# Transformer of ternary and fp4 feed-forwards with softmax and gated linear attention

A Trainium2 kernel in raw Bass, and a series of changes to it. Each change is traced through the code, then its result is given.

The activations stay in the SBUF tile `x`, and six sublayers named in `KINDS` update it in turn: ternary feed-forward, softmax attention, ternary, fp4, gated linear attention, fp4. Each compute engine has its own instruction stream that walks the sublayers, and counting semaphores order the streams; `past(n, key)` gives the count that the earlier sublayers leave behind. A feed-forward runs FC = 8 steps: TensorE fills banks 4 to 7 (4 and 5 for fp4), ScalarE applies Silu or Gelu, VectorE splits the result into `hh` and `hl`, and a second loop adds the down projection to `x`. Softmax attention loops over B = 4 batches with 16 pipelined steps each. The linear sublayer loops over NK = 16 heads of four units, while the sync engine reloads `w_in` and `w_out` for each head.

## The inputs

The reference program's inputs, by name, type and shape:

~~~text
L0_attn_x: float32 [4, 256, 256]
L0_attn_Wq: float32 [256, 256]
L0_attn_Wk: float32 [256, 256]
L0_attn_Wv: float32 [256, 256]
L0_attn_Wo: float32 [256, 256]
L0_ffn_W_up: float32 [1024, 256]
L0_ffn_W_gate: float32 [1024, 256]
L0_ffn_W_down: float32 [256, 1024]
L1_attn_W_qkv: float32 [8192, 256]
L1_attn_W_z: float32 [4096, 256]
L1_attn_W_b: float32 [32, 256]
L1_attn_W_a: float32 [32, 256]
L1_attn_W_out: float32 [256, 4096]
L1_attn_conv_w: float32 [8192, 4]
L1_attn_dt_bias: float32 [32]
L1_attn_A_log: float32 [32]
L1_attn_norm_w: float32 [128]
L1_ffn_up_kernel: float32 [256, 1024]
L1_ffn_up_bias: float32 [1024]
L1_ffn_down_kernel: float32 [1024, 256]
L1_ffn_down_bias: float32 [256]
~~~

## The kernel

This version passes the check below. Parts that the changes do not touch are left out, as marked.

~~~python
from contextlib import ExitStack
import numpy as np
import concourse.bass as bass
from concourse import mybir
ALU = mybir.AluOpType
ACT = mybir.ActivationFunctionType
F32 = mybir.dt.float32
F16 = mybir.dt.float16
BF16 = mybir.dt.bfloat16
I32 = mybir.dt.int32
AX_X = mybir.AxisListType.X
P = 128
B, T, D = 4, 256, 256
N = B * T
NT = N // P
DC = D // P
HALF = 512
F = 1024
FC = F // P
LN_EPS = 1e-5
H0, DH0 = 16, 16
NK, NV, DK = 16, 32, 128
TAPS = 4
NORM_EPS = 1e-6
LEVELS = 7
BLOCK4 = 32
def host_constants():
    r = np.arange(P)
    p, c = r[:, None], r[None, :]
    out = [p == c, p <= c, p > c, p < c]
    out.append(((p % 2 == 0) & (c == p + 1)) | (p == c))
    for level in range(1, LEVELS):
        s = 2 ** level
        out.append(((p // (2 * s) == c // (2 * s)) & (p // s % 2 == 1) & (c // s % 2 == 0)) | (p == c))
    return np.concatenate([m.astype(np.float32) for m in out], axis=1)
N_CONST = 4 + LEVELS
def host_causal():
    t = np.arange(T)
    m = (t[None, :] <= t[:, None]).astype(np.float32)
    return np.ascontiguousarray(m.reshape(2, P, T).transpose(1, 0, 2).reshape(P, 2 * T))
def build(nc, io, out, stop=99):
    ctx = ExitStack()
    with ctx:
        def sb(name, shape, dt=F32):
            return ctx.enter_context(nc.sbuf_tensor(name, shape, dt))
        def sem(name):
            return ctx.enter_context(nc.semaphore(name))
        bank = [ctx.enter_context(nc.psum_tensor(f"bank{i}", [P, 512], F32)) for i in range(8)]
# ... lines 49 to 64 left out
        stage = [arena[:, i * 2 * F:(i + 1) * 2 * F] for i in range(3)]
        tern = [sb(f"tern{i}", [P, 2 * F], BF16) for i in range(3)]
        absum = sb("absum", [P, 4])
        coef = sb("coef", [P, 16])
        act_s = xn[:, 0:NT // 2, :].rearrange("p (a t) d -> p a (t d)", a=2)
        hid = xn[:, NT // 2:NT, :].rearrange("p (a t) d -> p a (t d)", a=2)
        hh = sb("hh", [P, FC, N], F16)
        hl = sb("hl", [P, FC, N], F16)
        fp4 = [sb(f"fp4_{i}", [P, 2 * F], BF16) for i in range(2)]
        raw4 = arena[:, 3 * 2 * F:4 * 2 * F]
        mag4 = arena[:, 4 * 2 * F:5 * 2 * F]
        cnt4 = arena[:, 5 * 2 * F:6 * 2 * F]
        cmp4 = arena[:, 6 * 2 * F:7 * 2 * F]
        cod4 = [sb(f"cod4_{i}", [P, 2 * F], BF16) for i in range(2)]
        blk4 = sb("blk4", [P, 2 * F // BLOCK4])
        half4 = sb("half4", [P, 2 * F // BLOCK4])
        inv4 = sb("inv4", [P, 2 * F // BLOCK4])
        upb = sb("upb", [P, FC])
        bias_e = sb("bias_e", [P, 1])
        downb = sb("downb", [P, D])
        wqkv = sb("wqkv", [P, 3, DC, D])
        wo0 = sb("wo0", [P, DC, D])
        causal = sb("causal", [P, 2, T])
        parity = sb("parity", [P, 2])
        qpar = sb("qpar", [P, 2, DC, T])
        kT0 = sb("kT0", [P, DC, T])
        vT0 = sb("vT0", [P, DC, T])
        v0 = sb("v0", [P, 2, H0, DH0 + 1])
        sm = sb("sm", [P, 2, 2, T])
        smax = sb("smax", [P, 2, 2])
        nmax = sb("nmax", [P, 2, 2])
        prob = sb("prob", [P, 2, 2, T])
        probT = sb("probT", [P, 2, 4, P])
        den = sb("den", [P, 2, H0])
        o0 = sb("o0", [P, 2, D])
        oT0 = sb("oT0", [P, 2, DC, P])
        w_in = sb("w_in", [P, (4 + 2) * DC * P + 4 * TAPS])
# ... lines 102 to 109 left out
        GB, GG, GE, GN, GD = range(5)
        hs = [sb(f"hs{i}", [P, 5, 2, 2]) for i in range(2)]
        def placer(space, words):
            used = [0]
            def place(name, shape):
                size = int(np.prod(shape[1:]))
                view = space[:, used[0]:used[0] + size]
# ... lines 117 to 202 left out
        KINDS = ["ternary", "softmax", "ternary", "fp4", "linear", "fp4"]
        norm = {"stats": NT, "aggr": NT, "eps": 2, "rstd": 2, "xn": NT, "xnT_turned": 2 * DC, "xh": 2 * DC}
        ff = norm | {"xl": 2 * DC, "hid": 2 * FC, "hh": 2 * FC, "hl": 2 * FC, "down": NT, "x_done": NT}
        GIVES = {"ternary": ff | {"up": 4 * FC, "act": 2 * FC}, "fp4": ff | {"up": 2 * FC, "bias": 1, "bias_e": FC},
                 "softmax": norm | {"x_done": NT}, "linear": norm}
        shared = {k: sem(k) for k in (*ff, "up", "act", "bias", "bias_e")}
        SOFTMAX = ("proj", "projected", "v_turned", "v", "scores", "masked", "nmax", "prob", "prob_turned",
                   "probT_act", "probT_dve", "pv", "recip", "o", "o_turned", "oT", "out_proj")
        LINEAR = ("ba", "gate", "zw0", "sums", "esum", "heads",
# ... lines 212 to 217 left out
        S = [shared | own.get(kind, {}) for kind in KINDS]
        def past(n, key):
            return sum(GIVES[kind].get(key, 0) for kind in KINDS[:n])
        def x_final(eng, n, tiles):
            if n == 0:
                eng.wait_ge(s_x, 16)
            elif KINDS[n - 1] == "linear":
                eng.wait_ge(S[n - 1]["x"], 4 * (NK - 1) + (tiles + 1) // 2)
            else:
                eng.wait_ge(S[n - 1]["x_done"], past(n - 1, "x_done") + tiles)
        G = NT // 2
        def norm_vector(dve, n):
            s = S[n]
            exact = KINDS[n] in ("softmax", "linear")
            for g in range(2):
# ... lines 233 to 235 left out
                for t in range(g * G, g * G + G):
                    dve.wait_ge(s["stats"], past(n, "stats") + t + 1)
                    dve.bn_aggr(mv[:, t, :], stats[:, t, :]).then_inc(s["aggr"], 1)
            for g in range(2):
                dve.wait_ge(s["rstd"], past(n, "rstd") + g + 1)
                for t in range(g * G, g * G + G):
                    dve.tensor_scalar(xn[:, t, :], x[:, t, :], mv[:, t, 0:1], rstd[:, t:t + 1],
                                      ALU.subtract, ALU.mult).then_inc(s["xn"], 1)
            if not exact:
                for i in range(2 * DC):
                    g, c = divmod(i, DC)
                    dve.wait_ge(s["xh"], past(n, "xh") + i + 1)
                    dve.tensor_tensor(xl[:, c, g * HALF:(g + 1) * HALF], bank[i][:, :],
                                      xh[:, c, g * HALF:(g + 1) * HALF], ALU.subtract).then_inc(s["xl"], 1)
        def norm_gpsimd(pool, n):
            s = S[n]
            for g in range(2):
                pool.wait_ge(s["aggr"], past(n, "aggr") + (g + 1) * G)
                pool.tensor_scalar(rstd[:, g * G:g * G + G], mv[:, g * G:g * G + G, 1], LN_EPS, None,
                                   ALU.add).then_inc(s["eps"], 1)
                pool.wait_ge(s["eps"], past(n, "eps") + g + 1)
                pool.tensor_tensor(rstd[:, g * G:g * G + G], rstd[:, g * G:g * G + G],
                                   power[:, 0:1].to_broadcast([P, G]), ALU.pow).then_inc(s["rstd"], 1)
        def norm_tensor(pe, n):
# ... lines 260 to 262 left out
            for g in range(2):
                pe.wait_ge(s["xn"], past(n, "xn") + (g + 1) * G)
                for c in range(DC):
                    for t in range(G):
# ... lines 267 to 269 left out
        def norm_scalar(act, n):
            s = S[n]
            exact = KINDS[n] in ("softmax", "linear")
            for i in range(2 * DC):
                g, c = divmod(i, DC)
                act.wait_ge(s["xnT_turned"], past(n, "xnT_turned") + i + 1)
                dst = xnT if exact else xh
                act.activation(dst[:, c, g * HALF:(g + 1) * HALF], bank[i][:, :], ACT.Copy).then_inc(s["xh"], 1)
        def loop(eng, count, body):
            body(0)
            with eng.Fori(1, count) as i:
                body(i)
        def ff_weights(n):
            return (tern_up, tern_gate, tern_down) if KINDS[n] == "ternary" else (fp4_up, None, fp4_down)
        def ff_tensor(pe, n):
# ... lines 285 to 288 left out
            else:
                pe.wait_ge(s_f4, 8)
            pe.wait_ge(s["xl"], past(n, "xl") + 2 * DC)
            def step(e):
                for half in range(2):
                    if type(e) is not int:
                        pe.wait_ge(s["hid"], past(n, "hid") + 2 * e + half - 1)
                    for w, ps in ((up, bank[4 + half]), (gate, bank[6 + half])):
                        if w is None:
                            continue
                        for k in range(DC):
                            for part in (xh, xl):
                                mm = pe.matmul(ps[:, :], w[:, k, bass.ds(e * P, P)],
                                               part[:, k, half * HALF:(half + 1) * HALF],
                                               start=(k == 0 and part is xh), stop=(k == DC - 1 and part is xl))
                        mm.then_inc(s["up"], 1)
            loop(pe, FC, step)
            pe.wait_ge(s["hl"], past(n, "hl") + 2 * FC)
            def tile(tp):
                for j in range(2):
                    if type(tp) is not int:
                        pe.wait_ge(s["x_done"], past(n, "x_done") + 2 * tp + j - 1)
                    for e in range(FC):
                        for part in (hh, hl):
                            mm = pe.matmul(bank[j][:, 0:D], part[:, e, bass.ds(tp * 2 * P + j * P, P)],
                                           down[:, e, :], start=(e == 0 and part is hh),
                                           stop=(e == FC - 1 and part is hl))
                    mm.then_inc(s["down"], 1)
            loop(pe, NT // 2, tile)
        def ff_scalar(act, n):
            s = S[n]
            if KINDS[n] == "ternary":
                act.wait_ge(s_cf, 4)
            else:
                act.wait_ge(s_b4, 32)
            def step(e):
                for half in range(2):
                    if type(e) is not int:
                        act.wait_ge(s["hl"], past(n, "hl") + 2 * e + half - 1)
                    if KINDS[n] == "ternary":
                        act.wait_ge(s["up"], past(n, "up") + 4 * e + 2 * half + 1)
                        act.activation(act_s[:, half, :], bank[4 + half][:, :], ACT.Silu,
                                       scale=coef[:, 0:1]).then_inc(s["act"], 1)
                    else:
                        act.wait_ge(s["bias_e"], past(n, "bias_e") + e + 1)
                        act.wait_ge(s["up"], past(n, "up") + 2 * e + half + 1)
                        act.activation(act_s[:, half, :], bank[4 + half][:, :], ACT.Gelu_apprx_tanh,
                                       bias=bias_e[:, :]).then_inc(s["hid"], 1)
            loop(act, FC, step)
        def ff_vector(dve, n):
            s = S[n]
            if KINDS[n] == "fp4":
                dve.wait_ge(s_b4, 32)
            def step(e):
                if KINDS[n] == "fp4":
                    dve.wait_ge(s["hid"], past(n, "hid") + 2 * e)
                    dve.tensor_scalar(bias_e[:, :], upb[:, bass.ds(e, 1)], 1.0, None,
                                      ALU.mult).then_inc(s["bias_e"], 1)
                for half in range(2):
                    k = 2 * e + half
                    cols = slice(half * HALF, (half + 1) * HALF)
                    if KINDS[n] == "ternary":
                        dve.wait_ge(s["act"], past(n, "act") + k + 1)
                        dve.wait_ge(s["up"], past(n, "up") + 2 * k + 2)
                        h = hid[:, half, :]
                        dve.scalar_tensor_tensor(h, bank[6 + half][:, :], coef[:, 1:2], act_s[:, half, :],
                                                 ALU.mult, ALU.mult).then_inc(s["hid"], 1)
                    else:
                        h = act_s[:, half, :]
                    dve.wait_ge(s["hid"], past(n, "hid") + k + 1)
                    hi = hh[:, bass.ds(e, 1), cols].squeeze(1)
                    lo = hl[:, bass.ds(e, 1), cols].squeeze(1)
                    dve.tensor_copy(hi, h).then_inc(s["hh"], 1)
                    dve.wait_ge(s["hh"], past(n, "hh") + k + 1)
                    dve.tensor_tensor(lo, h, hi, ALU.subtract).then_inc(s["hl"], 1)
            loop(dve, FC, step)
            if KINDS[n] == "fp4":
                dve.wait_ge(s["bias"], past(n, "bias") + 1)
            def tile(tp):
                for j in range(2):
                    dve.wait_ge(s["down"], past(n, "down") + 2 * tp + j + 1)
                    xt = x[:, bass.ds(2 * tp + j, 1), :].squeeze(1)
                    scale = coef[:, 2:3] if KINDS[n] == "ternary" else 0.5
                    dve.scalar_tensor_tensor(xt, bank[j][:, 0:D], scale, xt,
                                             ALU.mult, ALU.add).then_inc(s["x_done"], 1)
            loop(dve, NT // 2, tile)
        def ff_gpsimd(pool, n):
            s = S[n]
            if KINDS[n] != "fp4":
                return
            pool.wait_ge(s_b4, 32)
            pool.wait_ge(s["xn"], past(n, "xn") + NT)
            if n == 3:
                pool.tensor_scalar(downb[:, :], downb[:, :], 0.5, None, ALU.mult).then_inc(s_g4, 1)
                pool.wait_ge(s_g4, FP4_POOL + 1)
            pool.tensor_tensor(x[:, :, :], x[:, :, :], downb[:, :].unsqueeze(1).to_broadcast([P, NT, D]),
                               ALU.add).then_inc(s["bias"], 1)
        STEPS = 2 * H0 // 2
        def heads_of(m):
            tt, pair = divmod(m, H0 // 2)
            c, r = divmod(pair, H0 // 4)
            return tt, 2 * pair, c, slice(32 * r, 32 * r + 32)
        def softmax_tensor(pe, n):
            s = S[n]
            pe.wait_ge(s_w0, 80)
            pe.wait_ge(s["xh"], past(n, "xh") + 2 * DC)
            def batch(b):
                later = type(b) is not int
                if later:
                    pe.wait_ge(s["o"], 2 * b)
                    pe.wait_ge(s["x_done"], past(n, "x_done") + 2 * b)
                for w in range(3):
                    for c in range(DC):
                        for k in range(DC):
                            mm = pe.matmul(bank[w][:, c * T:(c + 1) * T], wqkv[:, w, k, c * P:(c + 1) * P],
                                           xnT[:, k, bass.ds(b * T, T)], start=(k == 0), stop=(k == DC - 1))
                    mm.then_inc(s["proj"], 1)
                pe.wait_ge(s["projected"], 4 * b + 4)
                for sb_ in range(2):
# ... lines 408 to 411 left out
                def scores(m):
                    tt, h, c, rows = heads_of(m)
                    if later or m >= 2:
                        pe.wait_ge(s["masked"], 32 * b + 2 * m - 2)
                    for j in range(2):
                        mm = pe.matmul(bank[4 + m % 2][:, j * T:(j + 1) * T],
# ... lines 418 to 420 left out
                def turn(m):
                    pe.wait_ge(s["prob"], 32 * b + 2 * m + 2)
                    if later or m >= 2:
                        pe.wait_ge(s["probT_act" if m % 2 else "probT_dve"], 8 * b + m // 2)
                    for j in range(2):
                        for k in range(2):
# ... lines 427 to 429 left out
                def weigh(m):
                    tt, h, c, rows = heads_of(m)
                    if m == 0:
                        pe.wait_ge(s["v"], b + 1)
                    pe.wait_ge(s["probT_act" if m % 2 else "probT_dve"], 8 * b + m // 2 + 1)
                    for j in range(2):
                        for k in range(2):
# ... lines 437 to 440 left out
                def tail(tt):
# ... lines 442 to 446 left out
                    if tt:
                        pe.wait_ge(s["x_done"], past(n, "x_done") + 2 * b + 1)
                    for k in range(DC):
                        mm = pe.matmul(bank[3][:, 0:D], oT0[:, tt, k, :], wo0[:, k, :],
# ... lines 451 to 463 left out
        def softmax_scalar(act, n):
            s = S[n]
            act.wait_ge(s_par, 16)
            def batch(b):
                later = type(b) is not int
                act.wait_ge(s["proj"], 3 * b + 1)
                for j in range(2):
                    act.activation(qpar[:, j, :, :], bank[0][:, :].rearrange("p (c t) -> p c t", c=DC), ACT.Copy,
                                   scale=parity[:, j:j + 1]).then_inc(s["projected"], 1)
                for w, dst in ((1, kT0), (2, vT0)):
                    act.wait_ge(s["proj"], 3 * b + w + 1)
                    act.activation(dst[:, :, :], bank[w][:, :].rearrange("p (c t) -> p c t", c=DC),
                                   ACT.Copy).then_inc(s["projected"], 1)
                for m in range(STEPS + 1):
                    if m < STEPS:
                        act.wait_ge(s["nmax"], 16 * b + m + 1)
                        if later or m >= 2:
                            act.wait_ge(s["prob_turned"], 16 * b + m - 1)
                        for j in range(2):
                            act.activation(prob[:, m % 2, j, :], sm[:, m % 2, j, :], ACT.Exp,
                                           bias=nmax[:, m % 2, j:j + 1]).then_inc(s["prob"], 1)
                    k = m - 1
                    if k >= 0 and k % 2:
                        act.wait_ge(s["prob_turned"], 16 * b + k + 1)
                        if later or k >= 2:
                            act.wait_ge(s["pv"], 16 * b + k - 1)
                        act.activation(probT[:, 1, :, :], bank[7][:, :].rearrange("p (a t) -> p a t", a=4),
                                       ACT.Copy).then_inc(s["probT_act"], 1)
                    if m == 11:
                        turned(act, b, 0)
                turned(act, b, 1)
            def turned(act, b, tt):
                act.wait_ge(s["o_turned"], 2 * b + tt + 1)
                act.activation(oT0[:, tt, :, :], bank[2][:, 0:D].rearrange("p (c t) -> p c t", c=DC),
                               ACT.Copy).then_inc(s["oT"], 1)
            loop(act, B, batch)
        def softmax_vector(dve, n):
            s = S[n]
            dve.wait_ge(s_w0, 80)
            def batch(b):
                later = type(b) is not int
                dve.wait_ge(s["v_turned"], b + 1)
                if not later:
                    dve.wait_ge(s_v1, 1)
                for m in range(STEPS + 1):
                    if m < STEPS:
                        dve.wait_ge(s["scores"], 16 * b + m + 1)
                        if later or m >= 2:
                            dve.wait_ge(s["prob"], 32 * b + 2 * m - 2)
                    if m:
                        dve.wait_ge(s["masked"], 32 * b + 2 * m)
                        dve.tensor_scalar(nmax[:, (m - 1) % 2, :], smax[:, (m - 1) % 2, :], -1.0, None,
                                          ALU.mult).then_inc(s["nmax"], 1)
                    else:
                        dve.tensor_copy(v0[:, :, :, 0:DH0].rearrange("p k h d -> p (k h) d"),
                                        bank[3][:, :].rearrange("p (a d) -> p a d", d=DH0)).then_inc(s["v"], 1)
                    if m < STEPS:
                        for j in range(2):
                            dve.tensor_tensor_reduce(out=sm[:, m % 2, j, :], in0=bank[4 + m % 2][:, j * T:(j + 1) * T],
                                                     in1=causal[:, m // 8, :], scale=1.0 / T ** 0.5, scalar=-3.0e38,
                                                     op0=ALU.mult, op1=ALU.max,
                                                     accum_out=smax[:, m % 2, j:j + 1]).then_inc(s["masked"], 1)
                    k = m - 1
                    if k >= 0 and k % 2 == 0:
                        dve.wait_ge(s["prob_turned"], 16 * b + k + 1)
                        if later or k >= 2:
                            dve.wait_ge(s["pv"], 16 * b + k - 1)
                        dve.tensor_copy(probT[:, 0, :, :], bank[6][:, :].rearrange("p (a t) -> p a t", a=4))\
                            .then_inc(s["probT_dve"], 1)
                    if m == 11:
                        normal(dve, b, 0)
                    if m == 13:
                        add(dve, b, 0)
                normal(dve, b, 1)
                add(dve, b, 1)
            def normal(dve, b, tt):
                dve.wait_ge(s["pv"], 16 * b + 8 * tt + 8)
                pv = bank[tt][:, 0:H0 * 17].rearrange("p (h d) -> p h d", h=H0)
                dve.reciprocal(den[:, tt, :], pv[:, :, DH0]).then_inc(s["recip"], 1)
                dve.wait_ge(s["recip"], 2 * b + tt + 1)
                dve.tensor_tensor(o0[:, tt, :].rearrange("p (h d) -> p h d", h=H0), pv[:, :, 0:DH0],
                                  den[:, tt, :].unsqueeze(2).to_broadcast([P, H0, DH0]), ALU.mult)\
                    .then_inc(s["o"], 1)
            def add(dve, b, tt):
                dve.wait_ge(s["out_proj"], 2 * b + tt + 1)
                xt = x[:, bass.ds(2 * b + tt, 1), :].squeeze(1)
                dve.tensor_tensor(xt, xt, bank[3][:, 0:D], ALU.add).then_inc(s["x_done"], 1)
            loop(dve, B, batch)
        UNITS = NK * B
        def linear(n):
            s = S[n]
            class Front:
                def __init__(self, kh, b):
                    self.kh, self.b, self.p, self.u = kh, b, b % 2, 4 * kh + b
                def proj(self, pe):
                    u, b = self.u, self.b
                    pe.wait_ge(s_win, 16 * self.kh + 16)
                    pe.wait_ge(s["nv"], 2 * u)
                    pe.wait_ge(s["zg"], u)
                    for pair in range(2):
                        for j in range(2):
                            for k in range(DC):
                                mm = pe.matmul(bank[pair][:, j * T:(j + 1) * T],
                                               w_mix[:, k, (2 * pair + j) * P:(2 * pair + j + 1) * P],
                                               xnT[:, k, b * T:(b + 1) * T], start=(k == 0), stop=(k == DC - 1))
                        mm.then_inc(s["proj"], 1)
                def decays(self, pe):
                    u = self.u
                    pe.wait_ge(s["att"], 2 * u)
                    pe.wait_ge(s["dr"], 4 * u + 4)
                    pe.matmul(bank[2][:, :], after, dr[:, :, :], start=True, stop=True).then_inc(s["d"], 1)
                def kturn(self, pe):
                    u, m = self.u, mix[self.p]
                    pe.wait_ge(s["mix"], u + 1)
                    pe.wait_ge(s["ktok"], u)
                    pe.wait_ge(s["ssc"], u)
# ... lines 580 to 612 left out
                def taps(self, act):
                    u = self.u
                    act.wait_ge(s["mix"], u)
                    for c in range(4):
                        act.wait_ge(s["proj"], 2 * u + c // 2 + 1)
                        act.activation(cv[:, c, :], bank[c // 2][:, c % 2 * T:(c % 2 + 1) * T], ACT.Copy,
                                       scale=w_tap[:, c, TAPS - 1:TAPS]).then_inc(s["tap"], 1)
                def decay(self, act):
                    u = self.u
# ... lines 622 to 625 left out
                def tanh(self, act):
                    act.wait_ge(s["conv"], 12 * self.u + 12)
                    act.activation(th[:, :, :], cv[:, :, :], ACT.Tanh, scale=0.5).then_inc(s["tanh"], 1)
                def ktoken(self, act):
                    act.wait_ge(s["kturn"], self.u + 1)
                    act.wait_ge(s["ssq"], self.u + 1)
                    act.activation(ktok[self.p][:, :, :], bank[3][:, 0:256].rearrange("p (t c) -> p t c", t=2),
                                   ACT.Copy).then_inc(s["ktok"], 1)
                def vtoken(self, act):
                    u, p = self.u, self.p
# ... lines 636 to 641 left out
                def tanhz(self, act):
                    u = self.u
                    act.wait_ge(s["z"], u + 1)
                    act.wait_ge(s["zg"], u)
                    act.activation(thz[:, :], bank[1][:, :], ACT.Tanh, scale=0.5).then_inc(s["tanhz"], 1)
# ... lines 647 to 665 left out
                def silu(self, dve):
                    u = self.u
                    dve.wait_ge(s["tanh"], u + 1)
                    dve.scalar_tensor_tensor(mix[self.p][:, :, :], th[:, :, :], 1.0, cv[:, :, :],
                                             ALU.add, ALU.mult).then_inc(s["mix"], 1)
                def clamp(self, dve):
                    u, p = self.u, self.p
                    dve.wait_ge(s["ktok"], u + 1)
                    dve.wait_ge(s["ssq"], u + 1)
                    dve.tensor_scalar(ssc[p][:, :], bank[3][:, 256:260], 4e-24, None, ALU.max).then_inc(s["ssc"], 1)
# ... lines 676 to 692 left out
                def gatez(self, dve):
                    dve.wait_ge(s["tanhz"], self.u + 1)
                    dve.scalar_tensor_tensor(zg[self.p][:, :, :].rearrange("p t c -> p (t c)"), thz[:, :], 1.0,
                                             bank[1][:, :], ALU.add, ALU.mult).then_inc(s["zg"], 1)
# ... lines 697 to 748 left out
                def __init__(self, kh, b):
                    self.kh, self.b, self.p, self.u = kh, b, b % 2, 4 * kh + b
# ... lines 751 to 804 left out
                def new_state(self, pe):
                    u = self.u
                    pe.wait_ge(s["vs"], 2 * u + 2)
                    pe.matmul(bank[6][:, 0:256], ktok[self.p][:, 0, :], vs[:, :, :], start=True, stop=True)\
                        .then_inc(s["s"], 1)
# ... lines 810 to 842 left out
                def keep_state(self, act):
                    act.wait_ge(s["s"], self.u + 1)
                    act.activation(state[:, :, :], bank[6][:, 0:256].rearrange("p (h c) -> p h c", h=2),
                                   ACT.Copy).then_inc(s["state"], 1)
# ... lines 847 to 863 left out
                def keep_onT(self, act):
                    act.wait_ge(s["oturn"], self.u + 1)
                    act.activation(onT[:, :, :, :].rearrange("p t h i -> p (t h i)"), bank[6][:, :],
                                   ACT.Copy).then_inc(s["onT"], 1)
# ... lines 868 to 1017 left out
            def units(eng, unit):
                first = Front(0, 0)
                first.is_later = False
                unit(eng, first, None)
                def head(kh, last):
                    for b in range(B):
                        f = None
                        if b < B - 1:
                            f = Front(kh, b + 1)
                        elif not last:
                            f = Front(kh + 1, 0)
                        if f:
                            f.is_later = True
                        unit(eng, f, Back(kh, b))
                with eng.Fori(0, NK - 1) as kh:
                    head(kh, False)
                head(NK - 1, True)
            return {"tensor": tensor_unit, "scalar": scalar_unit, "vector": vector_unit,
                    "gpsimd": gpsimd_unit}, units
        def linear_tensor(pe, n):
            s = S[n]
            pe.wait_ge(s_gw, 64)
            pe.wait_ge(s["xh"], past(n, "xh") + 2 * DC)
            for t in range(NT):
                for k in range(DC):
# ... lines 1043 to 1051 left out
        def linear_scalar(act, n):
# ... lines 1053 to 1056 left out
            act.wait_ge(s["ba"], 1)
            act.activation(gate["b"][:, :, :], ba[:, :, 0, :], ACT.Tanh, scale=0.5).then_inc(s["esum"], 1)
            act.wait_ge(s["gate"], 2)
            act.activation(gate["exp"][:, :, :], gate["abs"][:, :, :], ACT.Exp, scale=-1.0).then_inc(s["esum"], 1)
            act.wait_ge(s["esum"], 3)
            act.activation(gate["log"][:, :, :], gate["exp"][:, :, :], ACT.Ln, bias=1.0).then_inc(s["esum"], 1)
            act.wait_ge(s["sums"], 1)
            for j, name in enumerate(("abs", "exp")):
# ... lines 1065 to 1071 left out
            def across(tile):
                return tile[:, :].unsqueeze(1).to_broadcast([P, NT, NV])
            def by_head(name):
                return gate[name][:, :, :].rearrange("p t (k h) -> p k t h", k=NK)
# ... lines 1076 to 1098 left out
            dve.tensor_copy(heads[:, :, GD, :, :], by_head("exp")).then_inc(s["heads"], 1)
            dve.wait_ge(s["heads"], 4)
            dve.tensor_scalar(heads[:, :, GN, :, :].rearrange("p k t h -> p k (t h)"),
                              heads[:, :, GE, :, :].rearrange("p k t h -> p k (t h)"), -1.0, None,
                              ALU.mult).then_inc(s["heads"], 1)
            dve.wait_ge(s["heads"], 5)
            order, units = linear(n)
            units(dve, order["vector"])
        def linear_gpsimd(pool, n):
            s = S[n]
            pool.wait_ge(s_gw, 64)
            pool.tensor_scalar(normw[:, :], normw[:, :], 0.5, None, ALU.mult).then_inc(s["zw0"], 1)
            pool.wait_ge(s["zw0"], 1)
            pool.wait_ge(s_c, 16)
            order, units = linear(n)
            units(pool, order["gpsimd"])
        def linear_loads(sp, n):
            s = S[n]
            sizes = [P * w_in.shape[1], P * 2 * D]
            def part(name, start, size):
                flat = io[name].rearrange("k p c -> (k p c)")
                return flat[bass.ds(start, size)].rearrange("(p c) -> p c", p=P)
            w_out_flat = w_out[:, :, :].rearrange("p h d -> p (h d)")
            sp.dma_start(w_in[:, :], part("w_in", 0, sizes[0])).then_inc(s_win, 16)
            sp.dma_start(w_out_flat, part("w_out", 0, sizes[1])).then_inc(s_wout, 16)
            with sp.Fori(1, NK) as kh:
                sp.wait_ge(s["mix"], kh * B)
                sp.wait_ge(s["z"], kh * B)
                sp.dma_start(w_in[:, :], part("w_in", kh * sizes[0], sizes[0])).then_inc(s_win, 16)
                sp.wait_ge(s["op"], kh * B)
                sp.dma_start(w_out_flat, part("w_out", kh * sizes[1], sizes[1])).then_inc(s_wout, 16)
        FP4_POOL = 2 * 18
        @block.sync
        def _(sp):
            sp.dma_start(x[:, :, :], io["x"].rearrange("(t p) d -> p t d", p=P)).then_inc(s_x, 16)
            for i, name in enumerate(("w_up", "w_gate")):
                sp.dma_start(stage[i].rearrange("p (k e) -> p k e", k=DC),
                             io[name].rearrange("(k p) e -> p k e", p=P)).then_inc(s_w[i], 16)
            sp.dma_start(stage[2].rearrange("p (e d) -> p e d", e=FC),
                         io["w_down"].rearrange("(e p) d -> p e d", p=P)).then_inc(s_w[2], 16)
            for w, name in enumerate(("wq", "wk", "wv")):
                sp.dma_start(wqkv[:, w, :, :], io[name].rearrange("(k p) e -> p k e", p=P)).then_inc(s_w0, 16)
            sp.dma_start(wo0[:, :, :], io["wo"].rearrange("(k p) e -> p k e", p=P)).then_inc(s_w0, 16)
            sp.dma_start(causal[:, :, :], io["causal"].rearrange("p (a t) -> p a t", a=2)).then_inc(s_w0, 16)
            sp.dma_start(parity[:, :], io["parity"]).then_inc(s_par, 16)
            sp.dma_start(w_ba[:, :, :], io["w_ba"].rearrange("(k p) c -> p k c", p=P)).then_inc(s_gw, 16)
            for name, dst in (("dt", dtb), ("alog", alog), ("normw", normw)):
                sp.dma_start(dst[:, :], io[name].rearrange("(a d) -> a d", a=1).to_broadcast(list(dst.shape)))\
                    .then_inc(s_gw, 16)
            if stop > 4:
                linear_loads(sp, 4)
            x_final(sp, stop, NT)
            sp.dma_start(out.rearrange("(t p) d -> p t d", p=P), x[:, :, :]).then_inc(s_out, 16)
            sp.wait_ge(s_out, 16)
        @block.gpsimd
        def _(pool):
            def step(k):
                pool.wait_ge(s_g4, k)
            def fp4_codes(m):
                base = m * (FP4_POOL // 2)
                pool.wait_ge(s_q4, m + 1)
                shape = [P, 2 * F // BLOCK4, BLOCK4]
                def blocks(t):
                    return t.rearrange("p (b k) -> p b k", k=BLOCK4)
                pool.tensor_tensor(blocks(mag4), blocks(mag4), inv4[:, :].unsqueeze(2).to_broadcast(shape),
                                   ALU.mult).then_inc(s_g4, 1)
                step(base + 1)
                pool.tensor_scalar(cnt4, mag4, 0.25, None, ALU.is_ge).then_inc(s_g4, 1)
                k = base + 2
                for middle, units in ((0.75, 1.0), (1.25, 1.0), (1.75, 1.0), (2.5, 2.0), (3.5, 2.0), (5.0, 4.0)):
                    pool.tensor_scalar(cmp4, mag4, middle, units, ALU.is_ge, ALU.mult)\
                        .then_inc(s_g4, 1)
                    step(k + 1)
                    pool.tensor_tensor(cnt4, cnt4, cmp4, ALU.add).then_inc(s_g4, 1)
                    step(k + 2)
                    k += 2
                pool.tensor_scalar(cmp4, raw4, 0.0, 2.0, ALU.is_ge, ALU.mult).then_inc(s_g4, 1)
                step(k + 1)
                pool.tensor_scalar(cmp4, cmp4, -1.0, None, ALU.add).then_inc(s_g4, 1)
                step(k + 2)
                pool.tensor_tensor(blocks(cmp4), blocks(cmp4), half4[:, :].unsqueeze(2).to_broadcast(shape),
                                   ALU.mult).then_inc(s_g4, 1)
                step(k + 3)
                pool.tensor_tensor(cod4[m][:, :], cnt4, cmp4, ALU.mult).then_inc(s_g4, 1)
            pool.memset(power[:, 0:1], -0.5).then_inc(s_pow, 1)
            pool.memset(power[:, 1:2], 0.5).then_inc(s_pow, 1)
            pool.memset(ones[:, :], 1.0).then_inc(s_ones, 1)
            pool.memset(v0[:, :, :, DH0:DH0 + 1], 1.0).then_inc(s_v1, 1)
            pool.wait_ge(s_pow, 2)
            pool.dma_start(raw4.rearrange("p (t k) -> p t k", t=FC),
                           io["up4"].rearrange("(t p) k -> p t k", p=P)).then_inc(s_r4[0], 16)
            pool.dma_start(upb[:, :], io["up_b"]).then_inc(s_b4, 16)
            pool.dma_start(downb[:, :], io["down_b"].rearrange("(a d) -> a d", a=1).to_broadcast([P, D]))\
                .then_inc(s_b4, 16)
            norm_gpsimd(pool, 0)
            ff_gpsimd(pool, 0)
            for n in range(1, stop):
                norm_gpsimd(pool, n)
                if n == 1 and stop > 3:
                    fp4_codes(0)
                    pool.wait_ge(s_g4, FP4_POOL // 2)
                    pool.dma_start(raw4.rearrange("p (t k) -> p t k", t=DC),
                                   io["down4"].rearrange("(t p) k -> p t k", p=P)).then_inc(s_r4[1], 16)
                if n == 2 and stop > 3:
                    fp4_codes(1)
                if KINDS[n] in ("ternary", "fp4"):
                    ff_gpsimd(pool, n)
                if KINDS[n] == "linear":
                    linear_gpsimd(pool, n)
        @block.scalar
        def _(act):
            act.dma_start(consts[:, :], io["consts"]).then_inc(s_c, 16)
            for i in range(3):
                act.wait_ge(s_w[i], 16)
                act.activation(hh[:, 0:2, :].rearrange("p a b -> p (a b)"), stage[i], ACT.Abs,
                               accum_out=absum[:, i:i + 1]).then_inc(s_abs, 1)
                act.wait_ge(s_abs, i + 1)
            for n in range(stop):
                if n:
                    pass
                norm_scalar(act, n)
                if KINDS[n] in ("ternary", "fp4"):
                    ff_scalar(act, n)
                if KINDS[n] == "softmax":
                    softmax_scalar(act, n)
                if KINDS[n] == "linear":
                    linear_scalar(act, n)
        @block.tensor
        def _(pe):
            pe.wait_ge(s_abs, 3)
            pe.wait_ge(s_ones, 1)
            pe.matmul(bank[7][:, 0:3], ones[:, :], absum[:, 0:3], start=True, stop=True).then_inc(s_tot, 1)
            norm_tensor(pe, 0)
            ff_tensor(pe, 0)
            for n in range(1, stop):
                if n == 3:
                    for m in range(2):
                        pe.wait_ge(s_idb, 1)
                        pe.wait_ge(S[2]["x_done"], past(3, "x_done"))
                        pe.wait_ge(s_g4, (m + 1) * FP4_POOL // 2)
                        rows, cols = (FC, DC) if m == 0 else (DC, FC)
                        for i in range(4):
                            if m == 1:
                                pe.wait_ge(s_f4, i + 1)
                            for j in range(4):
                                b = 4 * i + j
                                c, r = divmod(b, rows)
                                mm = pe.transpose(bankh[i][:, j * P:(j + 1) * P],
                                                  cod4[m][:, r * cols * P + c * P:r * cols * P + (c + 1) * P],
                                                  identb[:, :])
                            mm.then_inc(s_t4, 1)
                norm_tensor(pe, n)
                if KINDS[n] in ("ternary", "fp4"):
                    ff_tensor(pe, n)
                if KINDS[n] == "softmax":
                    softmax_tensor(pe, n)
                if KINDS[n] == "linear":
                    linear_tensor(pe, n)
# ... lines 1257 to 1324 left out
_IO = {}
def linear_inputs(w_qkv, w_z, conv_w):
    def blocks(w):
        w = w.reshape(NK * 4, P, *w.shape[1:])
        v = w[2 * NK:].reshape(NK, 2, *w.shape[1:])
        return np.stack([w[:NK], w[NK:2 * NK], v[:, 0], v[:, 1]], axis=1)
    mix = blocks(w_qkv).reshape(NK, 4, P, DC, P).transpose(0, 4, 3, 1, 2).reshape(NK, P, -1)
    z = w_z.reshape(NK, 2 * P, DC, P).transpose(0, 3, 2, 1).reshape(NK, P, -1)
    taps = blocks(conv_w).transpose(0, 2, 1, 3).reshape(NK, P, -1)
    return np.ascontiguousarray(np.concatenate([mix, z, taps], axis=2))
def layouts(i):
    c = np.ascontiguousarray
    return {
        "x": c(i["L0_attn_x"]).reshape(N, D),
        "w_up": c(i["L0_ffn_W_up"].T), "w_gate": c(i["L0_ffn_W_gate"].T), "w_down": c(i["L0_ffn_W_down"].T),
        "up4": c(i["L1_ffn_up_kernel"].T), "down4": c(i["L1_ffn_down_kernel"].T),
        "up_b": c(i["L1_ffn_up_bias"].reshape(FC, P).T), "down_b": c(i["L1_ffn_down_bias"]),
        "wq": c(i["L0_attn_Wq"]), "wk": c(i["L0_attn_Wk"]), "wv": c(i["L0_attn_Wv"]), "wo": c(i["L0_attn_Wo"]),
        "w_ba": c(np.concatenate([i["L1_attn_W_b"], i["L1_attn_W_a"]]).T),
        "dt": c(i["L1_attn_dt_bias"]), "alog": c(i["L1_attn_A_log"]), "normw": c(i["L1_attn_norm_w"]),
        "w_in": linear_inputs(i["L1_attn_W_qkv"], i["L1_attn_W_z"], i["L1_attn_conv_w"]),
        "w_out": c(i["L1_attn_W_out"].T.reshape(NK, 2, P, D).transpose(0, 2, 1, 3).reshape(NK, P, -1)),
        "consts": host_constants(), "causal": host_causal(),
        "parity": (np.arange(P)[:, None] // DH0 % 2 == np.arange(2)[None, :]).astype(np.float32),
    }
def kernel(**inputs):
    import concourse.bacc as bacc
    from concourse.bass_utils import run_bass_kernel_spmd
    stop = inputs.pop("stop", 99)
    nc = bacc.Bacc("TRN2", target_bir_lowering=False, num_devices=1)
    arrays = layouts({k: np.asarray(v) for k, v in inputs.items()})
    io = {k: nc.dram_tensor(f"in_{k}", a.shape, mybir.dt.from_np(a.dtype), kind="ExternalInput").ap()
          for k, a in arrays.items()}
    out = nc.dram_tensor("out", (N, D), F32, kind="ExternalOutput").ap()
    build(nc, io, out, min(stop, 6))
    r = run_bass_kernel_spmd(nc, [{f"in_{k}": a for k, a in arrays.items()}], core_ids=[0])
    return r.results[0]["out"].reshape(B, T, D)
~~~

## The check

Each version is built for the chip and then run in the instruction-level simulator with its race detector on. The run must end, and the outputs must be finite and agree with the reference within bounds. A version can fail by a data race (a PSUM bank conflict among them), a semaphore race, a deadlock, NaN or inf, wrong values, a read of memory that it has not written, or a refusal by the build. The simulator fills memory that was never written with NaN and refuses most reads of bytes that still belong to an earlier tile.

## Change 1, to the kernel above

~~~diff
--- before.py
+++ after.py
@@ -505,8 +505,11 @@
                 dve.wait_ge(s["v_turned"], b + 1)
                 if not later:
                     dve.wait_ge(s_v1, 1)
+                dve.tensor_copy(v0[:, :, :, 0:DH0].rearrange("p k h d -> p (k h) d"),
+                                bank[3][:, :].rearrange("p (a d) -> p a d", d=DH0)).then_inc(s["v"], 1)
                 for m in range(STEPS + 1):
                     if m < STEPS:
+                        tt = m // 8
                         dve.wait_ge(s["scores"], 16 * b + m + 1)
                         if later or m >= 2:
                             dve.wait_ge(s["prob"], 32 * b + 2 * m - 2)
~~~

The change adds a copy of `bank[3]` into `v0`, with an increment of `s["v"]`, ahead of the step loop in `softmax_vector`, keeps the copy at `m == 0`, and sets an unused `tt`. Two things are to be checked: whether `s["v"]` reaching `b + 1` means that batch `b` of `v0` is complete, and whether every write of `v0` is ordered against the reads in `weigh`.

`weigh` waits with `pe.wait_ge(s["v"], b + 1)`, which expects one increment per batch. Each batch now gives two: one ahead of the loop and one under `else` at m = 0. In batch 1 the value 2 is already there from batch 0, so the count no longer stands for a finished copy.

Reads against later writes are covered: `normal(dve, b, 1)` waits for `pv` at 16 * b + 16 before VectorE enters the next batch. That leaves the two writes of one batch. In batch 0 the first follows `v_turned` 1 and `s_v1` 1. The second waits only for `scores` 1, since the `prob` wait needs `later or m >= 2`, and `scores(0)` on TensorE has no wait on `v`.

Both copies fill the same 32 by 16 columns of `v0`. The Trainium skill's page "VectorE: DVE Perf Modes" says the drain between two ops is no data-visibility fence, so queue order settles nothing. This write-write race in batch 0 precedes the miscount in batch 1. Both copies carry the same bytes, so it breaks the race rule without changing a chip's `v0`.

Verdict: it fails with a data race.

Result: the version failed with a data race.

~~~text
RaceCondition: Single-core race (core 0)
WRITE(v0) without proper synchronization with prior op WRITE(v0) which is DVE instruction #131, but this WRITE is only synchronized with DVE instructions through #130.
Prior Instruction I-5477 : DVE TensorCopy wait:S[softmax_v_ones_set]>=1 out=[dt.float32@v0_set:[[544, 128], [17, 32], [1, 16]]] in=[dt.float32@bank3_set:[[512, 128], [1, 512]]]  update:S[softmax_v]++1
Current Instruction I-5479 : DVE TensorCopy wait:S[softmax_scores]>=1 out=[dt.float32@v0_set:[[544, 128], [17, 32], [1, 16]]] in=[dt.float32@bank3_set:[[512, 128], [1, 512]]]  update:S[softmax_v]++1
~~~

## Change 2, to the kernel above

~~~diff
--- before.py
+++ after.py
@@ -322,6 +322,8 @@
             else:
                 act.wait_ge(s_b4, 32)
             def step(e):
+                if KINDS[n] == "fp4":
+                    act.activation(bias_e[:, :], upb[:, bass.ds(e, 1)], ACT.Copy).then_inc(s["bias_e"], 1)
                 for half in range(2):
                     if type(e) is not int:
                         act.wait_ge(s["hl"], past(n, "hl") + 2 * e + half - 1)
@@ -337,13 +339,7 @@
             loop(act, FC, step)
         def ff_vector(dve, n):
             s = S[n]
-            if KINDS[n] == "fp4":
-                dve.wait_ge(s_b4, 32)
             def step(e):
-                if KINDS[n] == "fp4":
-                    dve.wait_ge(s["hid"], past(n, "hid") + 2 * e)
-                    dve.tensor_scalar(bias_e[:, :], upb[:, bass.ds(e, 1)], 1.0, None,
-                                      ALU.mult).then_inc(s["bias_e"], 1)
                 for half in range(2):
                     k = 2 * e + half
                     cols = slice(half * HALF, (half + 1) * HALF)
@@ -1114,19 +1110,16 @@
             units(pool, order["gpsimd"])
         def linear_loads(sp, n):
             s = S[n]
-            sizes = [P * w_in.shape[1], P * 2 * D]
-            def part(name, start, size):
-                flat = io[name].rearrange("k p c -> (k p c)")
-                return flat[bass.ds(start, size)].rearrange("(p c) -> p c", p=P)
-            w_out_flat = w_out[:, :, :].rearrange("p h d -> p (h d)")
-            sp.dma_start(w_in[:, :], part("w_in", 0, sizes[0])).then_inc(s_win, 16)
-            sp.dma_start(w_out_flat, part("w_out", 0, sizes[1])).then_inc(s_wout, 16)
+            sp.dma_start(w_in[:, :], io["w_in"][0]).then_inc(s_win, 16)
+            sp.dma_start(w_out[:, :, :], io["w_out"][0]).then_inc(s_wout, 16)
             with sp.Fori(1, NK) as kh:
-                sp.wait_ge(s["mix"], kh * B)
-                sp.wait_ge(s["z"], kh * B)
-                sp.dma_start(w_in[:, :], part("w_in", kh * sizes[0], sizes[0])).then_inc(s_win, 16)
-                sp.wait_ge(s["op"], kh * B)
-                sp.dma_start(w_out_flat, part("w_out", kh * sizes[1], sizes[1])).then_inc(s_wout, 16)
+                sp.wait_ge(s["proj"], 8 * kh)
+                sp.wait_ge(s["tap"], 16 * kh)
+                sp.wait_ge(s["conv"], 48 * kh)
+                sp.wait_ge(s["z"], 4 * kh)
+                sp.dma_start(w_in[:, :], io["w_in"][kh]).then_inc(s_win, 16)
+                sp.wait_ge(s["op"], 4 * kh)
+                sp.dma_start(w_out[:, :, :], io["w_out"][kh]).then_inc(s_wout, 16)
         FP4_POOL = 2 * 18
         @block.sync
         def _(sp):
@@ -1343,7 +1336,7 @@
         "w_ba": c(np.concatenate([i["L1_attn_W_b"], i["L1_attn_W_a"]]).T),
         "dt": c(i["L1_attn_dt_bias"]), "alog": c(i["L1_attn_A_log"]), "normw": c(i["L1_attn_norm_w"]),
         "w_in": linear_inputs(i["L1_attn_W_qkv"], i["L1_attn_W_z"], i["L1_attn_conv_w"]),
-        "w_out": c(i["L1_attn_W_out"].T.reshape(NK, 2, P, D).transpose(0, 2, 1, 3).reshape(NK, P, -1)),
+        "w_out": c(i["L1_attn_W_out"].T.reshape(NK, 2, P, D).transpose(0, 2, 1, 3)),
         "consts": host_constants(), "causal": host_causal(),
         "parity": (np.arange(P)[:, None] // DH0 % 2 == np.arange(2)[None, :]).astype(np.float32),
     }
~~~

The change moves the per-step write of `bias_e` from `ff_vector` to `ff_scalar`, and rewrites `linear_loads` with direct indexing, other waits and a four-dimensional host `w_out`. Two things are to be checked: whether each write of `bias_e` is ordered after the preceding step's Gelu reads, and whether the waits on `proj`, `tap`, `conv` and `z` cover every reader of `w_in` before its reload.

In the first fp4 sublayer, n = 3, ScalarE issues for e = 0 the copy into `bias_e`, the Gelu of half 0 and the Gelu of half 1; then for e = 1 the next copy into `bias_e`. The waits in front of that second copy are `bias_e` at 1, raised by ScalarE's own first copy, and `up` at 64 + 2 = 66, raised by TensorE matmuls that depend on no Gelu of this step. The `hl` wait stands inside `for half in range(2):`, after the copy. The Gelus raise `hid`, and `ff_scalar` never waits for `hid`; the deleted VectorE line did. Standing later in the queue is no completion, so the copy of column 1 is unordered against the half-1 Gelu that still reads `bias_e`: a write-after-read race.

In `linear_loads`, a unit raises `proj` by 2 and `tap` by 4, `tanh` expects 12 of `conv`, and `tanhz` expects 1 of `z`. Four units give 8, 16, 48 and 4 per head, exactly the new waits, so `w_in` is covered. The run breaks earlier, in n = 3.

Verdict: it fails with a data race.

Result: the version failed with a data race.

~~~text
RaceCondition: Single-core race (core 0)
WRITE(bias_e) without proper synchronization with prior op READ(bias_e) which is Activation instruction #239, but this WRITE is only synchronized with Activation instructions through #237.
Prior Instruction I-846 : ACT Activation wait:S[up]>=66 out=[dt.float32@xn_set+512:[[2048, 128], [1, 512]]] in=[dt.float32@bank5_set:[[512, 128], [1, 512]], dt.float32@bias_e_set:[[1, 128], [1, 1]], 1, 0] func=ActivationFunctionType.Gelu_apprx_tanh  update:S[hid]++1
Current Instruction I-856 : ACT Activation out=[dt.float32@bias_e_set:[[1, 128], [1, 1]]] in=[dt.float32@upb_set:R[Activation_tmp_854][[8, 128], [1, 1]], 0, 1, 0] func=ActivationFunctionType.Copy  update:S[bias_e]++1
~~~

## Change 3, to the kernel above

~~~diff
--- before.py
+++ after.py
@@ -330,10 +330,9 @@
                         act.activation(act_s[:, half, :], bank[4 + half][:, :], ACT.Silu,
                                        scale=coef[:, 0:1]).then_inc(s["act"], 1)
                     else:
-                        act.wait_ge(s["bias_e"], past(n, "bias_e") + e + 1)
                         act.wait_ge(s["up"], past(n, "up") + 2 * e + half + 1)
                         act.activation(act_s[:, half, :], bank[4 + half][:, :], ACT.Gelu_apprx_tanh,
-                                       bias=bias_e[:, :]).then_inc(s["hid"], 1)
+                                       bias=upb[:, bass.ds(e, 1)]).then_inc(s["hid"], 1)
             loop(act, FC, step)
         def ff_vector(dve, n):
             s = S[n]
~~~

The change has the Gelu in `ff_scalar` take its bias directly from column `e` of `upb` and drops its wait on `s["bias_e"]`, while `ff_vector` still fills `bias_e`. Two things are to be checked: whether `bias=upb[:, bass.ds(e, 1)]` is a legal operand holding loaded data at every step, and whether successive writes of `bias_e` remain ordered without that wait.

`upb` has FC = 8 columns and `e` runs from 0 to 7, so `upb[:, bass.ds(e, 1)]` is one fp32 value per partition. One-column slices of wider tiles already serve as pointer operands, as in `bias=nmax[:, m % 2, j:j + 1]` and `scale=w_tap[:, c, TAPS - 1:TAPS]`, and `ff_vector` reads the same `bass.ds(e, 1)` column. The two DMAs that raise `s_b4` give 16 each, and `ff_scalar` waits for 32 before its loop, so `upb` has landed. No printed line writes it afterwards, so the dropped `bias_e` wait protected nothing that the Gelu now reads.

`bias_e` is written only by VectorE and read by nobody. Its write in step `e` is followed in the same queue by two `tensor_copy` calls that raise `hh`, and VectorE waits for `hh` at `past(n, "hh") + k + 1` for k = 2e and 2e + 1. That queue is strict FIFO, and the race messages above count an engine's instructions as synchronized through a number, so a wait for the `hh` of a later op covers the earlier write. With `hh` at 2e + 2 above `past(n, "hh")` the write of step `e` is ordered before that of step e + 1. The `hid` wait there needs only Gelus, which no longer wait for `bias_e`, so no circle arises.

Verdict: it passes the check.

Result: the version passed the check.
